# A change to a kernel

A Trainium2 kernel in raw Bass. Each change is traced through the code before it is run; then its result is given, and at the end why.

## The inputs

From the reference program:

~~~python
kernel_name = 'mk_early_fusion_d2_tok_img256_r4_3bea68'
~~~

The reference program's inputs, by name, type and shape:

~~~text
x: float32 [8, 3, 128, 128]
txt: float32 [8, 128, 64]
L0_tok_Wp: float32 [768, 64]
L0_tok_bp: float32 [64]
L0_tok_W1: float32 [2, 64]
L0_tok_b1: float32 [64]
L0_tok_W2: float32 [64, 64]
L0_tok_b2: float32 [64]
L0_attn_W_alpha: float32 [64, 64]
L0_attn_W_beta: float32 [64, 64]
L0_attn_W_unary: float32 [64, 64]
L0_attn_b_unary: float32 [64]
L0_attn_W_r: float32 [64, 64]
L0_ffn_ln1_w: float32 [64]
L0_ffn_ln2_w: float32 [64]
L0_ffn_wq: float32 [64, 64]
L0_ffn_wk: float32 [32, 64]
L0_ffn_wv: float32 [32, 64]
L0_ffn_wo: float32 [64, 64]
L0_ffn_router_w: float32 [8, 64]
L0_ffn_w1: float32 [8, 170, 64]
L0_ffn_w2: float32 [8, 64, 170]
L0_ffn_w3: float32 [8, 170, 64]
L1_attn_Wt: float32 [64, 32]
L1_attn_Wx: float32 [32, 64]
L1_attn_bh: float32 [32]
L1_attn_Wa: float32 [32, 1]
L1_attn_ba: float32 [1]
L1_ffn_Wr: float32 [64, 8]
L1_ffn_br: float32 [8]
L1_ffn_W1: float32 [8, 64, 128]
L1_ffn_b1: float32 [8, 128]
L1_ffn_W2: float32 [8, 128, 64]
L1_ffn_b2: float32 [8, 64]
L1_ffn_gamma: float32 [64]
L1_ffn_beta: float32 [64]
~~~

## The kernel

This version passes the check below. Parts that the changes do not touch are left out, as marked.

~~~python
from contextlib import ExitStack
import numpy as np
import concourse.bass as bass
from concourse import mybir
ALU = mybir.AluOpType
ACT = mybir.ActivationFunctionType
F32 = mybir.dt.float32
BF16 = mybir.dt.bfloat16
X = mybir.AxisListType.X
B = 8
CH, HW, PS = 3, 128, 16
NPS = HW // PS
NPATCH = NPS * NPS
TXT = 128
N = NPATCH + TXT
D = 64
P = N // 2
NT = 2 * B
TOK = B * N
KC = CH * PS * PS // 128
PAIRS = B // 2
CW = 2 * N
NH, NKV, HD = 4, 2, 16
NE, HID = 8, 170
HALL = NE * HID
MT = -(-HALL // 128)
MPAD = MT * 128
U = 32
IB = 128 // U
NCH = P // IB
RND = 8
FE = 128
CAP = float(-(-TOK * 5 // (4 * 8)))
NEG = -1e30
# ... lines 35 to 41 stand in the diff
ROOT = {}
_at = 0
for _name, _n in (("z1", PAIRS), ("xn", PAIRS), ("z2", 1), ("xr", PAIRS), ("z3", PAIRS), ("z4", PAIRS), ("y", PAIRS)):
    ROOT[_name] = _at
    _at += _n
W64 = {}
# ... lines 48 to 54 stand in the diff
NW64 = _at
# ... lines 56 to 74 stand in the diff
            "gmm",
            "z1", "zT_mm", "zT", "gv_mm", "v_sb", "zv_mm", "zv", "p_mm", "p_sb", "lo_mm", "hz1", "h1",
            "xn", "z2", "xT_mm", "xT", "v_mm", "vall", "qk_mm", "rope_cs", "keys", "s_mm", "nmax", "mT_mm", "mT",
            "st_mm", "p_exp", "p_sel", "sq", "mx0", "y_mm", "y_rec", "y_sb", "pr_mm", "x2",
            "xr", "rT_mm", "rT", "lg_mm", "lg_max", "lg_exp", "wp3", "wT_mm", "wT", "up0_mm", "u3", "up1_mm", "up_mm", "silu", "bw", "hh",
            "dn_mm", "ym", "ymT_mm", "h2",
# ... lines 81 to 87 stand in the diff
        eyes = sb("eyes", [128, NEYE])
        xP = sb("xP", [128, KC, B * NPATCH])
        wpT = sb("wpT", [128, KC, D])
        t66 = sb("t66", [D + 2, D])
        t3 = sb("t3", [3, D + NPATCH])
        hid = sb("hid", [D + 2, NPATCH])
        idb = sb("idb", [128, 128], BF16)
        sel = sb("sel", [128, MPAD], BF16)
        GT = sb("GT", [D, D])
        GC = sb("GC", [128, 2 * D])
        def w(name, lo=0, hi=None):
            at, n = W64[name]
            return w64[:, at + lo:at + (n if hi is None else hi)]
        def c(name):
            at, n = C128[name]
            return c128[:, at:at + n]
        ident = eyes[:, 0:128]
        H = sb("H", [P, NT, D])
        Z = sb("Z", [P, NT, D])
        Y = sb("Y", [P, NT, D])
# ... lines 108 to 116 left out
        dg = sb("dg", [P, NT])
        TA = sb("TA", [128, TOK])
# ... lines 119 to 122 left out
        Vall = sb("Vall", [P, NT, NKV, 2 * HD])
        mT = sb("mT", [128, B, N])
        mx = sb("mx", [P, B, 2, 128])
        SP_ = sb("SP_", [128, 2, 2, NH, 3 * P])
        mask = sb("mask", [P, P], BF16)
# ... lines 128 to 130 left out
        ones = sb("ones", [128, 128])
# ... lines 132 to 142 left out
        qp = sb("qp", [P, 2, B, 3, U], BF16)
        qr = sb("qr", [P, NT, U])
        kb = xP[0:3 * U, 0:3, :].rearrange("p k n -> p (k n)")
        khi = xP[0:3 * U, 3:5, :].rearrange("p k n -> p (k n)").bitcast(BF16)[:, 0:TOK]
        RH = sb("RH", [3 * U + 6, B, 2, N], BF16)
        LQ_ = sb("LQ_", [128, B, NCH, 128], BF16)
        LQ = LQ_[0:3 * U + 6]
        TH = SP_[:, :, :, :, :].rearrange("p a b c d -> p (a b c d)")[:, 0:12 * CW].rearrange("p (s j n) -> p s j n", s=4, j=3)
        AL = mT[:, 0:2, :]
        ast = sb("ast", [128, 2, 4])
        PT2 = mT[0:P, 2:4, :]
# ... lines 154 to 170 stand in the diff
            for x in dims:
                n *= x
            v = ps[0:rows, i, 0:n]
            if len(dims) == 2:
                v = v.rearrange("p (a b) -> p a b", a=dims[0])
            if len(dims) == 3:
                v = v.rearrange("p (a b c) -> p a b c", a=dims[0], b=dims[1])
            return v
        chosen = bank(7, P, 4, NT * NE).rearrange("p k (t e) -> p k t e", t=NT)
        pr, oh = chosen[:, 0], chosen[:, 1:4]
        total = bank(2, P, NT)
        def mm(out_, lhsT, rhs, start=True, stop=True, **k):
            return nc.tensor.matmul(out_, lhsT, rhs, start=start, stop=stop, **k)
        def bc(ap, n):
            return ap.unsqueeze(2).to_broadcast([ap.shape[0], ap.shape[1], n])
        def after(eng, name, n):
            if not isinstance(n, int) or n > 0:
                eng.wait_ge(S[name], n)
        block = ctx.enter_context(nc.Block())
        @block.sync
        def _(sp):
            for k in range(0, KC, 2):
                sp.dma_start(xP[:, k, :], patches[:, k, :]).then_inc(S["ld_x0"], 16)
            sp.dma_start(eyes[:, :], eye_d).then_inc(S["ld_eye"], 16)
            sp.dma_start(H[NPATCH:P, 0:NT:2, :], txt[:, 0:P - NPATCH, :].rearrange("b p d -> p b d")
                         ).then_inc(S["ld_txt"], 16)
            sp.dma_start(H[:, 1:NT:2, :], txt[:, P - NPATCH:TXT, :].rearrange("b p d -> p b d")
                         ).then_inc(S["ld_txt"], 16)
            sp.dma_start(c128[:, :], c128_d).then_inc(S["ld_c"], 16)
# ... lines 200 to 205 stand in the diff
                for half in range(2):
                    sp.dma_start(qrows[half, images].rearrange("b a p u -> p (b a) u"),
                                 qp[:, half, images, :, :].rearrange("p b a u -> p (b a) u")).then_inc(S["st_q"], 16)
                sp.wait_ge(S["st_q"], 32 * (c0 + 1))
                for b in range(2 * c0, 2 * c0 + 2):
                    for half in range(2):
                        row = 3 * U + 3 * half
                        sp.dma_start(LQ[row:row + 3, b, :, :].rearrange("o c q -> o (c q)"),
                                     qrows[half, b].rearrange("a p u -> a (p u)")).then_inc(S[f"ld_q{c0}"], 16)
            for g in range(PAIRS):
                if g < PAIRS - 1:
                    sp.wait_ge(S["y_out"], g + 1)
                else:
                    sp.wait_ge(S["y_last"], 1)
                for i in range(2):
                    sp.dma_start(out[2 * g:2 * g + 2, i * P:(i + 1) * P, :].rearrange("b p d -> p b d"),
                                 Y[:, 4 * g + i:4 * g + 4:2, :]).then_inc(S["st_out"], 16)
            sp.wait_ge(S["st_out"], 32 * PAIRS)
        @block.gpsimd
        def _(pool):
            pool.dma_start(idb[:, :], idb_d).then_inc(S["ld_b"], 16)
            pool.dma_start(sel[:, :], sel_d).then_inc(S["ld_b"], 16)
            pool.dma_start(mask[:, :], mask_d).then_inc(S["ld_b"], 16)
            pool.dma_start(RH[3 * U:3 * U + 6, :, :, :], hot_d).then_inc(S["ld_hot"], 16)
# ... lines 230 to 245 left out
            nc.gpsimd.tensor_tensor(HZ[:, :, :], H[:, :, :], Z[:, :, :], ALU.add).then_inc(S["hz1"], 1)
# ... lines 247 to 273 left out
            def with_beta(t, n):
                nc.gpsimd.tensor_tensor(H[:, t, :], H[:, t, :], c("beta")[0:P].unsqueeze(1).to_broadcast([P, n, D]),
                                        ALU.add).then_inc(S["hb"], 1)
            pool.wait_ge(S["z5"], PAIRS - 1)
            with_beta(slice(0, NT - 4), NT - 4)
            inv_root("z4", PAIRS - 1, rstd)
            pool.wait_ge(S["z5"], PAIRS)
            with_beta(slice(NT - 4, NT), 4)
            pool.wait_ge(S["hb"], 2)
            def last_sum(g):
# ... lines 284 to 286 left out
                nc.gpsimd.tensor_tensor(Y[:, t, :], Y[:, t, :], bc(rstd[:, t], D), ALU.mult).then_inc(S["y_unit"], 1)
                pool.wait_ge(S["y_unit"], g + 1)
                nc.gpsimd.tensor_tensor(Y[:, t, :], Y[:, t, :], H[:, t, :], ALU.add).then_inc(S["y_out"], 1)
# ... lines 290 to 294 left out
        def _(act):
            act.dma_start(wpT[:, :, :], wpatch).then_inc(S["ld_tok"], 16)
            act.dma_start(t66[:, :], tok66).then_inc(S["ld_tok"], 16)
            act.dma_start(t3[:, :], tok3).then_inc(S["ld_tok"], 16)
            for k in range(1, KC, 2):
                act.dma_start(xP[:, k, :], patches[:, k, :]).then_inc(S["ld_x1"], 16)
            act.dma_start(w64[:, :], w64_d).then_inc(S["ld_w64"], 16)
# ... lines 302 to 304 left out
            nc.scalar.copy(embS[:, :], bank(4, 128, B * NPATCH)).then_inc(S["emb"], 1)
# ... lines 306 to 309 left out
            nc.scalar.copy(GT[:, :], bank(3, D, D)).then_inc(S["gc_ready"], 1)
            def feature_major(dst, done, ready):
                for g in range(PAIRS):
                    act.wait_ge(done, g + 1)
                    nc.scalar.copy(dst[0:D, g * CW:(g + 1) * CW], bank(g, D, CW)).then_inc(ready, 1)
            def rows_in(q):
                act.wait_ge(S["zT_mm"], q + 1)
                nc.scalar.copy(TA[0:D, q * CW:(q + 1) * CW], bank(q, D, CW)).then_inc(S["zT"], 1)
            def values_in(q):
                act.wait_ge(S["gv_mm"], q + 1)
                nc.scalar.copy(V[:, 4 * q:4 * q + 4, :], bank(4 + q, P, 4, 2 * D)[:, :, D:2 * D]).then_inc(S["v_sb"], 1)
            def sums_in(half):
                act.wait_ge(S["zv_mm"], half + 1)
                nc.scalar.copy(ZV[:, 4 * D * half:4 * D * (half + 1)], bank(half, D, 4 * D)).then_inc(S["zv"], 1)
            def products_in(half):
                act.wait_ge(S["p_mm"], half + 1)
                nc.scalar.copy(PB[0:D, 4 * half:4 * half + 4, :], bank(2 + half, D, 4, D)).then_inc(S["p_sb"], 1)
# ... lines 327 to 338 left out
            for g in range(PAIRS):
                act.wait_ge(S["xT_mm"], g + 1)
                nc.scalar.copy(TB[0:D, g * CW:(g + 1) * CW], bank(XB[g], D, CW)).then_inc(S["xT"], 1)
            act.wait_ge(S["v_mm"], 1)
            nc.scalar.copy(Vall[:, :, :, 0:HD].rearrange("p t k e -> p (t k) e"), bank(4, P, NT * NKV, HD)).then_inc(S["vall"], 1)
            for g in range(PAIRS):
                act.wait_ge(S["mT_mm"], g + 1)
                nc.scalar.copy(mT[:, 2 * g:2 * g + 2, :].rearrange("p b n -> p (b n)"), bank(4 + g, 128, CW)).then_inc(S["mT"], 1)
# ... lines 347 to 359 left out
            for g in range(PAIRS):
                act.wait_ge(S["rT_mm"], g + 1)
                nc.scalar.copy(TA[:, g * CW:(g + 1) * CW], bank(g, 128, CW)).then_inc(S["rT"], 1)
            act.wait_ge(S["lg_max"], 1)
            nc.scalar.activation(pr, lg[:, :, :], ACT.Exp).then_inc(S["lg_exp"], 1)
            def silu_of(g, m):
                rows = min(128, HALL - 128 * m)
# ... lines 367 to 369 left out
            for m in range(MT):
                if m == EARLY:
                    act.wait_ge(S["wT_mm"], 1)
                    nc.scalar.copy(wT[:, :].rearrange("p (a b) -> p a b", a=2),
                                   ps[:, 5:7, :].bitcast(BF16)[:, :, 0:TOK // 2]).then_inc(S["wT"], 1)
                act.wait_ge(S["up0_mm"], m + 1)
                silu_of(0, m)
                if m < POOLED:
                    act.wait_ge(S["silu"], m + 1)
                    nc.scalar.copy(bw[:, m % 2, :], ps[:, 3 * (m % 2) + 1, 0:CW]).then_inc(S["u3"], 1)
            def silus(g):
                for m in range(MT):
                    act.wait_ge(S["up1_mm"], (g - 1) * MT + (m + 1))
# ... lines 383 to 389 left out
            def out_ready(g):
                act.wait_ge(S["dn_mm"], g * MT + MT)
                nc.scalar.copy(ym[:, :], bank(6, 128, N)).then_inc(S["ym"], 1)
            def attention_rows(c0):
                act.wait_ge(S["aT_mm"], c0 + 1)
                nc.scalar.copy(TB[0:D, c0 * CW:(c0 + 1) * CW], bank(7, D, CW)).then_inc(S["aT"], 1)
            def biased_keys(c0):
                act.wait_ge(S["k_mm"], c0 + 1)
                nc.scalar.activation(kb[:, c0 * CW:(c0 + 1) * CW], bank(7, 3 * U, CW), ACT.Identity,
                                     bias=c("bh")[0:3 * U]).then_inc(S["kb"], 1)
# ... lines 400 to 402 left out
            def softmax_exp(b):
                act.wait_ge(S["amax"], b + 1)
                nc.scalar.activation(AL, AL, ACT.Exp).then_inc(S["aexp"], 1)
            def tanhs(b):
                for r in range(RND):
                    act.wait_ge(S["bld_mm"], b * RND + (r + 1))
# ... lines 409 to 414 left out
                        biased_keys(2 + b // 2)
                    if r == 3 and b > 0:
                        softmax_exp(b - 1)
            for b in range(B):
                tanhs(b)
            def last_features(g):
                act.wait_ge(S["fT_mm"], g + 1)
                nc.scalar.copy(TA[:, g * CW:(g + 1) * CW], bank(FT[g], 128, CW)).then_inc(S["fT"], 1)
            last_features(0)
# ... lines 424 to 455 stand in the diff
            def link(ins, base=0):
                count[0] += 1
                ins.then_inc(S["dve"], 1)
                dve.wait_ge(S["dve"], base + count[0])
            V_ = nc.vector
            def marked(ins):
                count[0] += 1
                ins.then_inc(S["dve"], 1)
                return count[0]
            def seen(n):
                dve.wait_ge(S["dve"], n)
# ... lines 467 to 474 left out
            def variance(g):
                t = slice(4 * g, 4 * g + 4)
                V_.tensor_scalar(rstd[:, t], mv[:, t, 1], 1e-5, None, ALU.add).then_inc(S["var"], 1)
# ... lines 478 to 482 left out
            def norm(src, dst, name, chunks=range(PAIRS)):
                ready = None
                for g in chunks:
                    n_stats = stats(src, g)
                    if ready is not None:
                        dve.wait_ge(S["rstd"], ROOT[name] + ready + 1)
                        standard(src, dst, rstd, ready).then_inc(S[name], 1)
# ... lines 490 to 494 left out
                standard(src, dst, rstd, ready).then_inc(S[name], 1)
# ... lines 496 to 498 left out
            dve.wait_ge(S["ld_txt"], 32)
# ... lines 500 to 506 left out
            for g in range(PAIRS + 1):
# ... lines 508 to 512 left out
                if g:
                    seen(n_centred[g - 1])
                    dve.wait_ge(S["rstd"], ROOT["z1"] + g)
                    scaled(Z, rstd, g - 1).then_inc(S["z1"], 1)
# ... lines 517 to 532 left out
            dve.wait_ge(S["ld_w64"], 16)
# ... lines 534 to 536 left out
            V_.tensor_scalar(w64[:, r0:w31], w64[:, r0:w31], w("ln2"), None, ALU.mult).then_inc(S["lnw_ready"], 1)
            def attended(q):
# ... lines 539 to 542 left out
                V_.scalar_tensor_tensor(H[:, t, :], Y[:, t, :], 1.0 / N, HZ[:, t, :], ALU.mult, ALU.add).then_inc(S["h1"], 1)
# ... lines 544 to 548 left out
            def second_stats(g):
# ... lines 550 to 552 left out
                V_.tensor_scalar(r2[:, t], mv[:, t, 1], 1.0 + 1e-6, 1e-11, ALU.mult, ALU.add).then_inc(S["var"], 1)
                if g == PAIRS - 1:
                    V_.tensor_scalar(rstd[:, :], mv[:, :, 1], 1e-5, None, ALU.add).then_inc(S["var"], 1)
# ... lines 556 to 584 left out
            for b in range(B):
# ... lines 586 to 588 left out
                V_.tensor_reduce(head_columns(b, 1), ps[0:P, bk:bk + NH, P:3 * P], axis=X, op=ALU.max).then_inc(S["nmax"], 1)
            dve.wait_ge(S["rstd"], ROOT["z2"] + 1)
            V_.tensor_tensor(Z[:, :, :], Z[:, :, :], bc(rstd[:, :], D), ALU.mult).then_inc(S["z2"], 1)
# ... lines 592 to 641 left out
            def unweighted(m):
                rows = min(128, HALL - 128 * m)
# ... lines 644 to 646 left out
            rank = c("rank")[0:P].unsqueeze(1).to_broadcast([P, NT, NE])
# ... lines 648 to 684 left out
            def weighted_0(m):
                rows = min(128, HALL - 128 * m)
# ... lines 687 to 730 left out
            def gated(g):
                for m in range(MT):
                    rows = min(128, HALL - 128 * m)
                    bk = 3 * (m % 2)
                    if m == 0:
                        dve.wait_ge(S["hh"], g * MT)
                    dve.wait_ge(S["silu"], g * MT + (m + 1))
                    V_.tensor_tensor(bw[0:rows, m % 2, :], silu[0:rows, m % 2, :], ps[0:rows, bk + 1, 0:CW],
                                     ALU.mult).then_inc(S["bw"], 1)
                    dve.wait_ge(S["bw"], g * MT + (m + 1))
                    dve.wait_ge(S["up_mm"], g * MT + (m + 1))
# ... lines 742 to 758 left out
                    if m == 10:
                        seen(n_mean)
                        dve.wait_ge(S["rstd"], ROOT["z3"] + g)
                        scaled(Z, rstd, g - 1).then_inc(S["z3"], 1)
            dve.wait_ge(S["bw"], MT)
# ... lines 764 to 771 left out
            def shift_rows(b):
                dve.wait_ge(S["al_mm"], (b + 1) * RND // 2)
                link(V_.tensor_reduce(ast[:, :, 0], bank(6, 128, 2, N), axis=X, op=ALU.max))
                link(V_.tensor_scalar(ast[:, :, 1], ast[:, :, 0], c("ba"), None, ALU.add))
                for k in range(2):
                    last = V_.tensor_scalar(AL[:, k, :], bank(6, 128, 2, N)[:, k, :], c("ba"), ast[:, k, 1:2],
                                            ALU.add, ALU.subtract)
                last.then_inc(S["amax"], 1)
            def divide_rows(b):
# ... lines 781 to 783 left out
                V_.tensor_tensor(AL, AL, bc(ast[:, :, 3], N), ALU.mult).then_inc(S["pn"], 1)
            def key_rows(b):
                dve.wait_ge(S["pt2_mm"], b + 1)
                rows = bank(7, P, 2, 256)
# ... lines 788 to 793 left out
            def add_context(b):
                dve.wait_ge(S["c_mm"], b + 1)
                V_.tensor_tensor(H[:, 2 * b:2 * b + 2, :], bank(7, P, 2, D), H[:, 2 * b:2 * b + 2, :],
                                 ALU.add).then_inc(S["h3"], 1)
            def feature_sums(g):
                dve.wait_ge(S["fT"], g + 1)
# ... lines 800 to 808 left out
            def ffn_input(g):
# ... lines 810 to 812 left out
                V_.tensor_tensor(XR[:, t, :, :], Y[:, t, :].unsqueeze(2).to_broadcast([P, 4, 2, D]),
                                 bc(rstd[:, t], D).unsqueeze(2).to_broadcast([P, 4, 2, D]), ALU.mult).then_inc(S["z4"], 1)
                V_.tensor_tensor(Z[:, t, :], Y[:, t, :], bc(rstd[:, t], D), ALU.mult).then_inc(S["z5"], 1)
# ... lines 816 to 841 left out
            V_.tensor_scalar(ms[0:D, :], ms[0:D, :], 1.0 / N, None, ALU.mult).then_inc(S["msum"], 1)
            dve.wait_ge(S["rl_mm"], 1)
            link(V_.tensor_reduce(rs[:, 0:1], bank(7, B, NE), axis=X, op=ALU.max))
            V_.tensor_scalar(rt[:, 0, :], bank(7, B, NE), rs[:, 0:1], None, ALU.subtract).then_inc(S["rl_max"], 1)
            dve.wait_ge(S["rl_exp"], 1)
            link(V_.reciprocal(rs[:, 1:2], rs[:, 1:2]))
            V_.tensor_scalar(rt[:, 2, :], rt[:, 1, :], rs[:, 1:2], None, ALU.mult).then_inc(S["wd"], 1)
            dve.wait_ge(S["ld_mm"], 1)
            link(V_.tensor_scalar(rt[:, 5, :], bank(6, B, NE), float(N), None, ALU.mult))
            link(V_.reciprocal(rt[:, 5, :], rt[:, 5, :]))
            link(V_.tensor_scalar(rt[:, 5, :], rt[:, 5, :], CAP, 1.0, ALU.mult, ALU.min))
            link(V_.tensor_tensor(rt[:, 2, :], rt[:, 2, :], rt[:, 5, :], ALU.mult))
            link(V_.tensor_reduce(rs[:, 2:3], rt[:, 2, :], axis=X, op=ALU.max))
            V_.tensor_scalar(rt[:, 3, :], rt[:, 2, :], rs[:, 2:3], None, ALU.subtract).then_inc(S["r2max"], 1)
# ... lines 856 to 907 stand in the diff
                variance(g)
                for t in range(4 * g, 4 * g + 4):
                    last = V_.scalar_tensor_tensor(Y[:, t, :], Y[:, t, :], mv[:, t, 0:1], c("gamma")[0:P],
                                                   ALU.subtract, ALU.mult)
                last.then_inc(S["y_mean"], 1)
            dve.wait_ge(S["hb"], 2)
            dve.wait_ge(S["y_mean"], PAIRS)
            dve.wait_ge(S["rstd"], ROOT["y"] + PAIRS)
            for t in range(NT - 4, NT):
                last = V_.scalar_tensor_tensor(Y[:, t, :], Y[:, t, :], rstd[:, t:t + 1], H[:, t, :], ALU.mult, ALU.add)
            last.then_inc(S["y_last"], 1)
        @block.tensor
        def _(pe):
            pe.wait_ge(S["ld_tok"], 48)
            mm(bank(0, D, NPATCH), t3[:, 0:D], t3[:, D:]).then_inc(S["hid_mm"], 1)
            pe.wait_ge(S["ld_x0"], 16 * (KC // 2))
            pe.wait_ge(S["ld_x1"], 16 * (KC // 2))
            pe.wait_ge(S["hid"], 1)
            pe.wait_ge(S["filled"], 1)
            for k in range(KC):
                low = D * (k % 2)
                mm(ps[low:low + D, 4, 0:B * NPATCH], wpT[:, k, :], xP[:, k, :], start=(k < 2), stop=(k == KC - 1),
                   skip_group_check=True)
            mm(ps[0:D, 4, 0:B * NPATCH].rearrange("p (b n) -> p b n", b=B), t66[:, :],
               hid[:, :].unsqueeze(1).to_broadcast([D + 2, B, NPATCH]), start=False, stop=True,
               skip_group_check=True).then_inc(S["emb_mm"], 1)
            pe.wait_ge(S["emb"], 1)
            pe.wait_ge(S["ld_eye"], 16)
# ... lines 936 to 938 left out
            pe.wait_ge(S["ld_w64"], 16)
            mm(bank(1, D, D), w("Wa")[0:D], w("Wb")[0:D])
            mm(bank(2, D + 1, D), w("Wu")[0:D], w("WrT")[0:D])
            mm(bank(3, D, D), w("Wb")[0:D], w("Wa")[0:D]).then_inc(S["gmm"], 1)
            pe.wait_ge(S["ld_c"], 16)
# ... lines 944 to 949 left out
            def keep_busy(n, bk=7):
                for _ in range(n):
                    mm(bank(bk, 128, 512), idb[:, :], idb[:, :].unsqueeze(1).to_broadcast([128, 4, 128]))
# ... lines 953 to 966 left out
            def through_weights(half):
                pe.wait_ge(S["zv"], half + 1)
                mm(bank(2 + half, D, 4 * D), GT[:, :], ZV[:, 4 * D * half:4 * D * (half + 1)]).then_inc(S["p_mm"], 1)
# ... lines 970 to 975 left out
            pe.wait_ge(S["ld_b"], 48)
# ... lines 977 to 1023 left out
            def scores(b):
# ... lines 1025 to 1027 left out
                for t in range(2):
                    for h in range(NH):
                        rows, a = slice(32 * h, 32 * h + 32), (2 * b + t) * P
# ... lines 1031 to 1054 left out
            def key_scores(b):
# ... lines 1056 to 1060 left out
                for part in range(2):
                    for k in range(2):
                        for h in range(NH):
                            rows = slice(32 * h, 32 * h + 32)
                            dst = ps[0:P, h, 2 * k * P:(2 * k + 2 - k) * P]
# ... lines 1066 to 1071 left out
            def weigh(b):
                pe.wait_ge(S["p_sel"], b + 1)
                after(pe, "x2", b - 3)
                for v in range(2):
                    for k in range(2):
                        for h in range(NH):
                            weights = Vall[:, 2 * b + k, h // 2, :] if v == 0 else ones[0:P, 0:32]
                            last = mm(ps[32 * h:32 * h + 32, 4 + b % 4, v * N + k * P:(v + 1) * N], weights,
                                      PT[:, b % 2, h, 2 * k * P:(2 * k + 2 - k) * P], start=(v == 0 and k == 0), stop=(k == 1),
                                      skip_group_check=True)
# ... lines 1082 to 1122 left out
            def up(g, m):
                rows = min(128, HALL - 128 * m)
# ... lines 1125 to 1133 left out
            def spread_weights(g, m):
                rows = min(128, HALL - 128 * m)
# ... lines 1136 to 1138 left out
            def down(g, m):
                rows = min(128, HALL - 128 * m)
# ... lines 1141 to 1143 left out
                w2 = c("w2").rearrange("p (m d) -> p m d", m=MT)[0:rows, m, :]
# ... lines 1145 to 1153 left out
            for m in range(MT):
                if m == 1:
                    pe.wait_ge(S["lg_max"], 1)
                if m == EARLY:
                    pe.wait_ge(S["wp3"], 1)
                    pe.wait_ge(S["ld_b"], 48)
                    for t in range(NT):
                        dst = ps[:, 5 + t // 8, :].bitcast(BF16)[:, (t % 8) * P:(t % 8 + 1) * P]
# ... lines 1162 to 1173 left out
            def attention_input(c0):
                pe.wait_ge(S["z3"], c0 + 1)
# ... lines 1176 to 1178 left out
            def attention_keys(c0):
                pe.wait_ge(S["aT"], c0 + 1)
                mm(bank(7, 3 * U, CW), w("wx"), TB[:, c0 * CW:(c0 + 1) * CW]).then_inc(S["k_mm"], 1)
            def attention_products(c0):
                pe.wait_ge(S["kb"], c0 + 1)
# ... lines 1184 to 1215 left out
            pe.wait_ge(S["ld_hot"], 16)
            pe.wait_ge(S["ld_rep"], 16 * B)
            was = c("was").rearrange("p (r u) -> p r u", r=RND)
# ... lines 1219 to 1225 left out
            def contract(b, r):
                pe.wait_ge(S["tanh"], b * RND + (r + 2))
# ... lines 1228 to 1286 left out
                            pe.wait_ge(S["aT"], PAIRS)
                        if b == 3:
                            pe.wait_ge(S["kb"], PAIRS)
                        keys_first(b - 1)
            for b in range(B):
                image(b)
            def last_transposes(g):
                pe.wait_ge(S["z4"], g + 1)
                for t in range(4):
# ... lines 1296 to 1380 stand in the diff
            L1_attn_Wx, L1_attn_bh, L1_attn_Wa, L1_attn_ba, L1_ffn_Wr, L1_ffn_br, L1_ffn_W1, L1_ffn_b1,
            L1_ffn_W2, L1_ffn_b2, L1_ffn_gamma, L1_ffn_beta):
    f = np.float32
    a = np.asarray
    def zeros(*s):
        return np.zeros(s, f)
    xp = a(x).reshape(B, CH, NPS, PS, NPS, PS).transpose(1, 3, 5, 0, 2, 4).reshape(KC, 128, B * NPATCH)
    d = {"patches": xp.transpose(1, 0, 2), "wpatch": a(L0_tok_Wp).reshape(KC, 128, D).transpose(1, 0, 2),
         "txt": a(txt)}
    wq, wk = a(L0_ffn_wq), a(L0_ffn_wk)
    def heads(wt, per, halves):
        o = zeros(D, 128)
        for h in range(NH):
            rows = wt[(h // per) * HD:(h // per + 1) * HD]
            for n, swap in enumerate(halves):
                at = 32 * h + n * HD
                o[:, at:at + HD] = (np.concatenate([rows[HD // 2:], rows[:HD // 2]]) if swap else rows).T
        return o
    def rows128(top, below=None):
        o = zeros(128, top.shape[1])
        o[:D] = top
        if below is not None:
            o[D:D + len(below)] = below
# ... lines 1404 to 1418 stand in the diff
    xy = np.stack([gx.ravel(), gy.ravel(), np.full(NPATCH, NPS - 1)]).astype(f) / f(NPS - 1)
    d["tok3"] = np.concatenate([np.concatenate([a(L0_tok_W1), a(L0_tok_b1)[None]]), xy], 1)
    inv = 1.0 / 10000.0 ** (np.arange(0, HD, 2, dtype=f) / HD)
    ang = np.outer(np.concatenate([inv, inv]).astype(f), np.arange(N, dtype=f)).astype(f)
    half = 2 * NH
    cos = np.tile(np.cos(ang), (half, 1))
    sin = np.tile(np.sin(ang) * np.where(np.arange(HD) < HD // 2, -1, 1)[:, None], (half, 1))
    first = (np.arange(128) % 32 < HD)[:, None]
    i = np.arange(P)
    d["mask"] = np.where(i[None] > i[:, None], NEG, 0).astype(f)
    wo = zeros(128, D)
    for h in range(NH):
        wo[32 * h:32 * h + HD] = a(L0_ffn_wo).T[HD * h:HD * (h + 1)]
    w2 = zeros(MPAD, D)
    w2[:HALL] = a(L0_ffn_w2).transpose(0, 2, 1).reshape(HALL, D)
    was = zeros(IB, U, RND, IB * RND)
    for r in range(RND):
        for q in range(IB):
            was[q, :, r, IB * r + q] = a(L1_attn_Wa)[:, 0]
    d["eye"] = np.concatenate([np.eye(128, dtype=f), np.tile(np.eye(D, dtype=f), (2, 1))], 1)
    cc = {"qtab": np.where(first, cos, sin), "cos": cos, "sin": sin,
          "neg": np.broadcast_to(np.where(np.arange(128) % 32 == 0, -1, 0)[:, None], (128, P)),
# ... lines 1441 to 1448 stand in the diff
    owner[:HALL] = np.arange(HALL) // HID
    sel = zeros(128, MPAD)
    for at in (0, 64):
        sel[at:at + 3 * NE] = np.concatenate([owner[None] == np.arange(NE)[:, None]] * 3)
    d["sel"] = sel
    halves = (np.tile(np.eye(U), (3, IB * NCH)) * 0x3F80).astype(np.uint16)
    d["rep"] = halves.view(f)
    hot = np.zeros((2, 3, B, 2, N), f)
    hot[0, :, :, 0], hot[1, :, :, 1] = 1, 1
    d["hot"] = hot.reshape(6, B, 2, N)
    return {k: np.ascontiguousarray(v) for k, v in d.items()}
def kernel(**inputs):
# ... lines 1461 to 1465 left out
    for name in _ARGS:
        arrays[f"in_{name}_dram"] = d[name]
        args.append(nc.dram_tensor(f"in_{name}_dram", d[name].shape, mybir.dt.from_np(d[name].dtype),
                                   kind="ExternalInput").ap())
    args.append(nc.dram_tensor("out_dram", (B, N, D), F32, kind="ExternalOutput").ap())
# ... lines 1471 to 1473 left out
~~~

## The check

Each version is built for the chip and then run in the instruction-level simulator with its race detector on. The run must end, and the outputs must be finite and agree with the reference within bounds. A version can fail by a data race, a semaphore race, a deadlock, NaN or inf, wrong values, a read of memory that it has not written, or a refusal by the build. The simulator fills memory that was never written with NaN and refuses most reads of bytes that still belong to an earlier tile.

## Change 1, to the kernel above

~~~diff
--- before.py
+++ after.py
@@ -35,7 +35,6 @@
 EARLY = 7
 POOLED = 6
 FT = (3, 4, 5, 6)
-EAGER = 8
 QK = (5, 0)
 XB = (0, 1, 3, 3)
 FILLS = 13
@@ -48,7 +47,7 @@
 _at = 0
 for _name, _n in (("Wa", D), ("Wb", D), ("Wu", D + 1), ("WrT", D), ("ln1", 1),
                   ("q", 128), ("k", 128), ("ks", 128), ("v", NKV * HD),
-                  ("rw", NE), ("w13", HALL), ("e1", NE // 2 * FE), ("ln2", 1),
+                  ("rw", NE), ("w13", HALL), ("ln2", 1),
                   ("wt", U), ("wx", 3 * U), ("wr", NE)):
     W64[_name] = (_at, _n)
     _at += _n
@@ -56,19 +55,20 @@
 C128 = {}
 _at = 0
 for _name, _n in (("qtab", N), ("cos", N), ("sin", N), ("neg", P), ("rank", NE), ("wo", D),
-                  ("w2", MT * D), ("was", RND * U), ("ba", 1), ("bh", 1), ("b1", NE), ("gamma", D), ("beta", D),
-                  ("e2", NE * D), ("b2", NE)):
+                  ("w2", MT * D), ("was", RND * U), ("ba", 1), ("bh", 1), ("gamma", D), ("beta", D)):
     C128[_name] = (_at, _n)
     _at += _n
 NC128 = _at
 NEYE = 128 + D
-def early_fusion(nc, patches, wpatch, txt, w64_d, tok66, tok3, eye_d, c128_d, idb_d, sel_d, rep_d, mask_d, hot_d, out):
+ET = FE + D + 2
+NEX = NE * ET + D + NE
+def early_fusion(nc, patches, wpatch, txt, w64_d, tok66, tok3, eye_d, c128_d, idb_d, sel_d, rep_d, mask_d, hot_d, experts_d, out):
     qrows = nc.dram_tensor("qrows", (2, B, 3, P, U), BF16, kind="Internal").ap()
     with ExitStack() as ctx:
         def sb(name, shape, dt=F32):
             return ctx.enter_context(nc.sbuf_tensor(name, shape, dt))
         S = {n: ctx.enter_context(nc.semaphore(n)) for n in (
-            "ld_x0", "ld_x1", "ld_txt", "ld_eye", "ld_w64", "ld_c", "ld_tok", "ld_b", "ld_hot", "ld_rep", "st_q", "ld_q0", "ld_q1", "ld_q2", "ld_q3", "st_out",
+            "ld_x0", "ld_x1", "ld_txt", "ld_eye", "ld_w64", "ld_c", "ld_tok", "ld_b", "ld_hot", "ld_ex", "ld_rep", "st_q", "ld_q0", "ld_q1", "ld_q2", "ld_q3", "st_out",
             "filled", "gc_ready", "gt_ready", "lnw_ready",
             "dve", "var", "rstd", "fo",
             "hid_mm", "hid", "emb_mm", "emb", "embT", "h0",
@@ -81,7 +81,7 @@
             "z3", "aT_mm", "aT", "q_mm", "q_read", "k_mm", "qp", "kb", "kp", "bld_mm", "tanh", "al_mm", "amax", "aexp", "pn",
             "pt2_mm", "pt2", "c_mm", "h3",
             "z4", "fT_mm", "fT", "msum", "rl_mm", "rl_max", "rl_exp", "ld_mm", "r2max", "r2exp", "p_less", "e2exp",
-            "wd", "idx", "z5", "hb", "dg", "wB_mm", "wbc", "w2s", "b2", "e1_mm", "gelu", "e2_mm", "oT",
+            "wd", "z5", "hb", "dg", "idx", "wk_mm", "wbc", "wdT_mm", "wdT", "take_mm", "w1s", "w2s", "e1_mm", "gelu",
             "o_mm", "y_mean", "y_unit", "y_out", "y_last")}
         w64 = sb("w64", [128, NW64])
         c128 = sb("c128", [128, NC128])
@@ -154,17 +154,19 @@
         ms = sb("ms", [128, B])
         rt = sb("rt", [B, 16, NE])
         rs = sb("rs", [B, 24])
-        dgw = Vall[0:B].rearrange("p t k e -> p (t k e)")[:, 0:B * NE]
-        wb2 = sb("wb2", [128, B, NE])
-        b2rows = sb("b2rows", [128, PAIRS])
-        wBC = sb("wBC", [128, B, NE])
+        EX = sb("EX", [128, NEX])
         m8 = sb("m8", [B, 8])
         i8 = sb("i8", [B, 8], mybir.dt.uint32)
-        W2S = SP_[:, :, :, :, :].rearrange("p a b c d -> p (a b c d)")[:, 0:B * NE * D].rearrange(
-            "p (b e d) -> p b e d", b=B, e=NE)
-        G1 = LQ_[:, :, :, :].rearrange("p b c q -> p (b c q)").bitcast(F32).rearrange(
-            "p (g e n) -> p g e n", g=PAIRS, e=NE)
-        oT = mT[:, 4:6, :]
+        chosen8 = sb("chosen8", [B, 2, NE])
+        dgw = sb("dgw", [B, B, 2])
+        wdT = sb("wdT", [NE, B])
+        wBC = sb("wBC", [128, B, 2])
+        b1s = sb("b1s", [128, PAIRS, 2, 2])
+        flat_sp = SP_[:, :, :, :, :].rearrange("p a b c d -> p (a b c d)")
+        W1S = flat_sp[:, 0:B * FE].rearrange("p (b f) -> p b f", b=B)
+        W2S = flat_sp[:, B * FE:B * FE + 2 * B * D].rearrange("p (g k i d) -> p g k i d", g=PAIRS, k=2, i=2)
+        G1 = LQ_[:, :, :, :].rearrange("p b c q -> p (b c q)").bitcast(F32)[:, 0:2 * TOK].rearrange(
+            "p (g k i n) -> p g k i n", g=PAIRS, k=2, i=2)
         ps = ctx.enter_context(nc.psum_tensor("ps", [128, 8, 512], F32))
         def bank(i, rows, *dims):
             n = 1
@@ -200,6 +202,7 @@
             chunks = LQ[0:3 * U, :, :, :].rearrange("p b c q -> p b (c q)").bitcast(F32)
             for b in range(B):
                 sp.dma_start(chunks[:, b, :], rep_d).then_inc(S["ld_rep"], 16)
+            sp.dma_start(EX[:, :], experts_d).then_inc(S["ld_ex"], 16)
             for c0 in range(PAIRS):
                 images = slice(2 * c0, 2 * c0 + 2)
                 sp.wait_ge(S["qp"], c0 + 1)
@@ -424,32 +427,34 @@
             softmax_exp(B - 1)
             last_features(1)
             last_features(2)
-            def gelus(numbers):
-                for n in numbers:
-                    c0, e = n // NE, n % NE
-                    act.wait_ge(S["e1_mm"], n + 1)
-                    nc.scalar.activation(G1[:, 2 * c0:2 * c0 + 2, e, :], ps[:, 2 * (n % 3):2 * (n % 3) + 2, 0:CW], ACT.Gelu,
-                                         bias=c("b1")[:, e:e + 1]).then_inc(S["gelu"], 1)
-            gelus(range(EAGER))
             last_features(PAIRS - 1)
             act.wait_ge(S["rl_max"], 1)
             nc.scalar.activation(rt[:, 1, :], rt[:, 0, :], ACT.Exp, accum_out=rs[:, 1:2]).then_inc(S["rl_exp"], 1)
             act.wait_ge(S["r2max"], 1)
             nc.scalar.activation(rt[:, 4, :], rt[:, 3, :], ACT.Exp, accum_out=rs[:, 3:4]).then_inc(S["r2exp"], 1)
             act.wait_ge(S["p_less"], 1)
-            nc.scalar.activation(rt[:, 13, :], rt[:, 13, :], ACT.Exp).then_inc(S["e2exp"], 1)
-            def token_rows(g):
-                if g == 0:
-                    act.wait_ge(S["b2"], 1)
-                act.wait_ge(S["e2_mm"], g + 1)
-                after(act, "o_mm", g - 1)
-                nc.scalar.activation(oT[:, g % 2, :], bank(6 + g % 2, 128, N), ACT.Identity, bias=b2rows[:, g:g + 1]
-                                     ).then_inc(S["oT"], 1)
-            gelus(range(EAGER, 2 * NE - 2))
-            token_rows(0)
-            gelus(range(2 * NE - 2, 2 * NE))
-            for g in range(1, PAIRS):
-                token_rows(g)
+            nc.scalar.activation(rt[:, 14, 0:2], rt[:, 13, 0:2], ACT.Exp, accum_out=rs[:, 12:13]).then_inc(S["e2exp"], 1)
+            nc.scalar.activation(rt[:, 15, 0:2], rt[:, 13, 0:2], ACT.Gelu)
+            def taken_rows(g):
+                act.wait_ge(S["take_mm"], g + 1)
+                for k in range(2):
+                    rows = slice(D * k, D * k + D)
+                    nc.scalar.copy(W1S[rows, 2 * g:2 * g + 2, :],
+                                   ps[rows, 4 + k, 0:2 * ET].rearrange("p (i x) -> p i x", i=2)[:, :, 0:FE]
+                                   ).then_inc(S["w1s"], 1)
+            def gelus(g):
+                for i in range(2):
+                    act.wait_ge(S["e1_mm"], 4 * g + 2 * i + 2)
+                    if i == 0:
+                        act.wait_ge(S["w2s"], g + 1)
+                    for k in range(2):
+                        nc.scalar.activation(G1[:, g, k, i, :], ps[:, 2 * i + k, 0:N], ACT.Gelu,
+                                             bias=b1s[:, g, k, i:i + 1]).then_inc(S["gelu"], 1)
+            taken_rows(0)
+            for g in range(PAIRS):
+                if g < PAIRS - 1:
+                    taken_rows(g + 1)
+                gelus(g)
         @block.vector
         def _(dve):
             count = [0]
@@ -856,52 +861,43 @@
             dve.wait_ge(S["r2exp"], 1)
             link(V_.reciprocal(rs[:, 3:4], rs[:, 3:4]))
             link(V_.tensor_scalar(rt[:, 7, :], rt[:, 4, :], rs[:, 3:4], None, ALU.mult))
-            def first_max8(src, dst, s):
-                link(V_.tensor_reduce(s, src, axis=X, op=ALU.max))
-                link(V_.tensor_scalar(dst, src, s, None, ALU.is_equal))
-                link(V_.tensor_tensor(dst, dst, c("rank")[0:B], ALU.mult))
-                link(V_.tensor_reduce(rs[:, 4:5], dst, axis=X, op=ALU.max))
-                link(V_.tensor_scalar(dst, dst, rs[:, 4:5], None, ALU.is_equal))
             link(V_.max(m8[:, :], rt[:, 7, :]))
+            V_.tensor_scalar(rt[:, 13, 0:2], m8[:, 0:2], m8[:, 0:1], None, ALU.subtract).then_inc(S["p_less"], 1)
             V_.max_index(i8[:, :], m8[:, :], rt[:, 7, :]).then_inc(S["idx"], 1)
-            link(V_.tensor_reduce(rs[:, 7:8], rt[:, 7, :], axis=X, op=ALU.max))
-            V_.tensor_scalar(rt[:, 13, :], rt[:, 7, :], rs[:, 7:8], None, ALU.subtract).then_inc(S["p_less"], 1)
-            first_max8(rt[:, 7, :], rt[:, 8, :], rs[:, 5:6])
-            link(V_.scalar_tensor_tensor(rt[:, 9, :], rt[:, 8, :], -2.0, rt[:, 7, :], ALU.mult, ALU.add))
-            first_max8(rt[:, 9, :], rt[:, 10, :], rs[:, 6:7])
-            link(V_.tensor_tensor(rt[:, 11, :], rt[:, 8, :], rt[:, 10, :], ALU.add))
+            dve.wait_ge(S["idx"], 1)
+            V_.tensor_tensor(chosen8[:, :, :], i8[:, 0:2].unsqueeze(2).to_broadcast([B, 2, NE]),
+                             EX[0:B, NE * ET + D:NEX].unsqueeze(1).to_broadcast([B, 2, NE]), ALU.is_equal)
             dve.wait_ge(S["e2exp"], 1)
-            link(V_.tensor_tensor(rt[:, 11, :], rt[:, 11, :], rt[:, 13, :], ALU.mult))
-            link(V_.tensor_reduce(rs[:, 12:13], rt[:, 11, :], axis=X, op=ALU.add))
-            link(V_.reciprocal(rs[:, 12:13], rs[:, 12:13]))
-            link(V_.tensor_scalar(rt[:, 12, :], rt[:, 11, :], rs[:, 12:13], None, ALU.mult))
-            eye = ident[0:B, 0:B]
-            V_.tensor_tensor(dgw.rearrange("p (b e) -> p b e", b=B), rt[:, 12, :].unsqueeze(1).to_broadcast([B, B, NE]),
-                             bc(eye, NE), ALU.mult).then_inc(S["dg"], 1)
-            dve.wait_ge(S["wB_mm"], 1)
-            V_.tensor_copy(wBC[:, :, :], bank(7, 128, B, NE)).then_inc(S["wbc"], 1)
+            link(V_.reciprocal(rs[:, 13:14], rs[:, 12:13]))
+            link(V_.tensor_scalar(rt[:, 12, 0:2], rt[:, 14, 0:2], rs[:, 13:14], None, ALU.mult))
+            V_.tensor_tensor(dgw[:, :, :], rt[:, 12, 0:2].unsqueeze(1).to_broadcast([B, B, 2]),
+                             bc(ident[0:B, 0:B], 2), ALU.mult).then_inc(S["dg"], 1)
+            link(V_.tensor_tensor(chosen8[:, :, :], chosen8[:, :, :], bc(rt[:, 12, 0:2], NE), ALU.mult))
+            V_.tensor_tensor(rt[:, 11, :], chosen8[:, 0, :], chosen8[:, 1, :], ALU.add).then_inc(S["dg"], 1)
+            dve.wait_ge(S["wk_mm"], 1)
+            V_.tensor_copy(wBC[:, :, :], bank(7, 128, B, 2)).then_inc(S["wbc"], 1)
+            dve.wait_ge(S["wdT_mm"], 1)
+            V_.tensor_copy(wdT[:, :], ps[0:NE, 6, 0:B]).then_inc(S["wdT"], 1)
             dve.wait_ge(S["wbc"], 1)
-            def scale_weights(b):
-                V_.tensor_tensor(W2S[:, b, :, :], c("e2").rearrange("p (e d) -> p e d", e=NE),
-                                 bc(wBC[:, b, :], D), ALU.mult).then_inc(S["w2s"], 1)
-            scale_weights(0)
-            n_products = marked(V_.tensor_tensor(wb2[:, :, :], wBC[:, :, :], c("b2").unsqueeze(1).to_broadcast([128, B, NE]),
-                                                 ALU.mult))
-            scale_weights(1)
-            seen(n_products)
-            V_.tensor_reduce(b2rows[0:D, :], wb2[0:D, 0:B:2, :], axis=X, op=ALU.add)
-            V_.tensor_reduce(b2rows[D:128, :], wb2[D:128, 1:B:2, :], axis=X, op=ALU.add).then_inc(S["b2"], 1)
-            for b in range(2, B):
-                scale_weights(b)
+            def scale_experts(g):
+                dve.wait_ge(S["take_mm"], g + 1)
+                dve.wait_ge(S["w1s"], 2 * g + 2)
+                taken = ps[:, 4:6, 0:2 * ET].rearrange("p k (i x) -> p k i x", i=2)
+                V_.tensor_copy(b1s[:, g, :, :], taken[:, :, :, FE + D])
+                V_.tensor_tensor(W2S[:, g, :, :, :], taken[:, :, :, FE:FE + D],
+                                 wBC[:, 2 * g:2 * g + 2, :].rearrange("p i k -> p k i").unsqueeze(3).to_broadcast([128, 2, 2, D]),
+                                 ALU.mult).then_inc(S["w2s"], 1)
+            for g in range(2):
+                scale_experts(g)
             dve.wait_ge(S["z5"], PAIRS)
             def with_residual(g):
                 dve.wait_ge(S["o_mm"], g + 1)
-                V_.tensor_tensor(Y[:, 4 * g:4 * g + 4, :].rearrange("p (i h) d -> p i h d", i=2),
-                                 Z[:, 4 * g:4 * g + 4, :].rearrange("p (i h) d -> p i h d", i=2),
-                                 ps[0:P, 6 + g % 2, N:N + 4 * D].rearrange("p (h i d) -> p i h d", h=2, i=2), ALU.add
+                V_.tensor_tensor(Y[:, 4 * g:4 * g + 4, :], Z[:, 4 * g:4 * g + 4, :], bank(6 + g % 2, P, 4, D), ALU.add
                                  ).then_inc(S["fo"], 1)
             for g in range(PAIRS):
                 with_residual(g)
+                if g < 2:
+                    scale_experts(g + 2)
                 dve.wait_ge(S["fo"], g + 1)
                 seen(stats(Y, g))
                 seen(moments(g))
@@ -1296,85 +1292,78 @@
                     last = nc.tensor.transpose(bank(FT[g], 128, 4, P)[:, t, :],
                                                XR[:, 4 * g + t, :, :].rearrange("p a d -> p (a d)"), ident[0:P, 0:P])
                 last.then_inc(S["fT_mm"], 1)
-            def hidden(n, i):
-                e, g = n % NE, n // NE * 2 + i
-                if i == 0:
-                    after(pe, "gelu", n - 2)
-                pe.wait_ge(S["fT"], g + 1)
-                k = e % 2
-                made = mm(ps[:, 2 * (n % 3) + i, 0:CW], w("e1", e // 2 * FE, (e // 2 + 1) * FE)[64 * k:64 * k + 64],
-                          TA[64 * k:64 * k + 64, g * CW:(g + 1) * CW])
-                if i == 1:
-                    made.then_inc(S["e1_mm"], 1)
-            def step(n):
-                hidden(n - 1, 1)
-                if n < 2 * NE:
-                    hidden(n, 0)
-            def mix(g, experts):
-                if experts[0] == 0:
-                    after(pe, "fo", g - 1)
-                    pe.wait_ge(S["w2s"], 2 * g + 2)
-                pe.wait_ge(S["gelu"], g // 2 * NE + experts[-1] + 1)
-                for e in experts:
-                    for i in range(2):
-                        last = mm(ps[64 * i:64 * i + 64, 6 + g % 2, 0:N], W2S[:, 2 * g + i, e, :],
-                                  G1[:, g, e, i * N:(i + 1) * N],
-                                  start=(e == 0), stop=(e == NE - 1), skip_group_check=True)
-                if experts[-1] == NE - 1:
-                    last.then_inc(S["e2_mm"], 1)
-            def mixed_to_tokens(g):
-                pe.wait_ge(S["oT"], g + 1)
-                for t in range(2):
-                    last = nc.tensor.transpose(ps[0:P, 6 + g % 2, N + 2 * D * t:N + 2 * D * (t + 1)],
-                                               oT[:, g % 2, t * P:(t + 1) * P], ident)
+            def take(g):
+                pe.wait_ge(S["idx"], 1)
+                if g == 0:
+                    pe.wait_ge(S["ld_ex"], 16)
+                    pe.wait_ge(S["fT"], PAIRS)
+                picks = []
+                for b in (2 * g, 2 * g + 1):
+                    _, pick = nc.values_load_multi_w_load_instructions(
+                        i8[b:b + 1, 0:2], engines=[mybir.EngineType.PE], min_val=0, max_val=NE - 1,
+                        skip_runtime_bounds_check_because="a column's number of the NE compared")
+                    picks.append(pick)
+                after(pe, "w2s", g)
+                for i in range(2):
+                    for k in range(2):
+                        last = mm(ps[:, 4 + k, i * ET:i * ET + ET - 1], ident, EX[:, bass.ds(picks[i][k] * ET, ET - 1)])
+                last.then_inc(S["take_mm"], 1)
+            def hidden(g):
+                pe.wait_ge(S["w1s"], 2 * g + 2)
+                for i in range(2):
+                    after(pe, "gelu", 4 * g + 2 * i - 2)
+                    for k in range(2):
+                        rows = slice(D * k, D * k + D)
+                        mm(ps[:, 2 * i + k, 0:N], W1S[rows, 2 * g + i, :],
+                           TA[rows, (2 * g + i) * N:(2 * g + i + 1) * N]).then_inc(S["e1_mm"], 1)
+            def mix(g):
+                pe.wait_ge(S["wdT"], 1)
+                pe.wait_ge(S["w2s"], g + 1)
+                after(pe, "fo", g - 1)
+                dst = bank(6 + g % 2, P, 2, 2, D)
+                for i in range(2):
+                    mm(dst[:, i], wdT[:, 2 * g + i:2 * g + i + 1].to_broadcast([NE, P]),
+                       EX[0:NE, NE * ET:NE * ET + D].unsqueeze(1).to_broadcast([NE, 2, D]),
+                       start=True, stop=False, skip_group_check=True)
+                    pe.wait_ge(S["gelu"], 4 * g + 2 * i + 2)
+                    for t in range(2):
+                        for k in range(2):
+                            last = mm(dst[:, i, t], G1[:, g, k, i, t * P:(t + 1) * P], W2S[:, g, k, i, :],
+                                      start=False, stop=(k == 1), skip_group_check=True)
                 last.then_inc(S["o_mm"], 1)
             contract(B - 1, RND - 2)
             last_transposes(0)
             last_transposes(1)
             values(B - 2)
             last_transposes(2)
-            hidden(0, 0)
-            step(1)
             keys_first(B - 1)
-            step(2)
             values(B - 1)
-            pe.wait_ge(S["fT"], PAIRS - 1)
-            for n in range(3, EAGER + 1):
-                step(n)
+            keep_busy(12, 0)
             last_transposes(PAIRS - 1)
+            keep_busy(4, 0)
             pe.wait_ge(S["msum"], 1)
             mm(bank(7, B, NE), ms[:, :], w("wr")).then_inc(S["rl_mm"], 1)
-            step(EAGER + 1)
+            keep_busy(6, 0)
             pe.wait_ge(S["wd"], 1)
             mm(bank(6, B, NE), ones[0:B, 0:B], rt[:, 2, :]).then_inc(S["ld_mm"], 1)
-            step(EAGER + 2)
-            keep_busy(16, 7)
-            step(EAGER + 3)
-            pe.wait_ge(S["idx"], 1)
-            vals = []
-            for b in range(B):
-                _, v = nc.values_load_multi_w_load_instructions(i8[b:b + 1, 0:2], engines=[mybir.EngineType.PE], min_val=0, max_val=NE - 1,
-                           skip_runtime_bounds_check_because="the index is of one of NE columns")
-                vals.append(v)
-            mm(ps[0:128, 6, 400:464], ident, c128[:, bass.ds(vals[3][1] * 64, 64)])
+            keep_busy(9, 0)
+            take(0)
             pe.wait_ge(S["dg"], 1)
-            mm(bank(7, 128, B * NE), ones[0:B, :], dgw).then_inc(S["wB_mm"], 1)
-            step(EAGER + 4)
-            step(EAGER + 5)
-            mix(0, range(NE))
-            step(EAGER + 6)
-            step(EAGER + 7)
-            step(EAGER + 8)
-            mix(1, range(NE))
-            mixed_to_tokens(0)
-            mix(2, range(NE - 2))
-            mixed_to_tokens(1)
-            mix(2, range(NE - 2, NE))
-            mix(3, range(NE // 2))
-            mixed_to_tokens(2)
-            mix(3, range(NE // 2, NE))
-            mixed_to_tokens(3)
-_ARGS = ("patches", "wpatch", "txt", "w64", "tok66", "tok3", "eye", "c128", "idb", "sel", "rep", "mask", "hot")
+            mm(bank(7, 128, 2 * B), ones[0:B, :], dgw[:, :, :].rearrange("p b k -> p (b k)")).then_inc(S["wk_mm"], 1)
+            pe.wait_ge(S["dg"], 2)
+            mm(ps[0:NE, 6, 0:B], rt[:, 11, :], ident[0:B, 0:B]).then_inc(S["wdT_mm"], 1)
+            hidden(0)
+            take(1)
+            hidden(1)
+            mix(0)
+            take(2)
+            hidden(2)
+            mix(1)
+            take(3)
+            hidden(3)
+            mix(2)
+            mix(3)
+_ARGS = ("patches", "wpatch", "txt", "w64", "tok66", "tok3", "eye", "c128", "idb", "sel", "rep", "mask", "hot", "experts")
 def _layout(x, txt, L0_tok_Wp, L0_tok_bp, L0_tok_W1, L0_tok_b1, L0_tok_W2, L0_tok_b2, L0_attn_W_alpha,
             L0_attn_W_beta, L0_attn_W_unary, L0_attn_b_unary, L0_attn_W_r, L0_ffn_ln1_w, L0_ffn_ln2_w, L0_ffn_wq,
             L0_ffn_wk, L0_ffn_wv, L0_ffn_wo, L0_ffn_router_w, L0_ffn_w1, L0_ffn_w2, L0_ffn_w3, L1_attn_Wt,
@@ -1404,15 +1393,23 @@
         return o
     w1, w3 = (a(x).reshape(HALL, D).T for x in (L0_ffn_w1, L0_ffn_w3))
     ln1, ln2 = (a(x)[:, None] for x in (L0_ffn_ln1_w, L0_ffn_ln2_w))
-    e1 = a(L1_ffn_W1).transpose(1, 0, 2)
+    experts = zeros(128, NEX)
+    each = experts[:, 0:NE * ET].reshape(128, NE, ET)
+    each[:, :, 0:FE] = np.concatenate([a(L1_ffn_W1).transpose(1, 0, 2)] * 2)
+    each[:, :, FE:FE + D] = a(L1_ffn_W2).transpose(1, 0, 2)
+    each[:, :, FE + D] = a(L1_ffn_b1).T
+    experts[:, 0:NE * ET] = each.reshape(128, NE * ET)
+    experts[0:NE, NE * ET:NE * ET + D] = a(L1_ffn_b2)
+    experts[:, NE * ET + D:] = np.arange(NE, dtype=f)
+    d["experts"] = experts
     cols = {"Wa": a(L0_attn_W_alpha), "Wb": a(L0_attn_W_beta),
             "Wu": np.concatenate([a(L0_attn_W_unary), a(L0_attn_b_unary)[:, None]], 1), "WrT": a(L0_attn_W_r).T,
             "ln1": ln1, "ln2": ln2,
             "q": heads(wq, 1, (0, 1)), "k": heads(wk, NH // NKV, (0, 0)), "ks": heads(wk, NH // NKV, (1, 1)), "v": a(L0_ffn_wv).T, "rw": a(L0_ffn_router_w).T,
             "w13": w1,
             "wt": a(L1_attn_Wt), "wx": np.concatenate([a(L1_attn_Wx).T] * 3, 1),
-            "e1": e1[:, 0::2].reshape(D, NE // 2 * FE), "wr": a(L1_ffn_Wr)}
-    below = {"w13": w3, "e1": e1[:, 1::2].reshape(D, NE // 2 * FE), "ln2": ln2, "wr": a(L1_ffn_br).reshape(1, NE)}
+            "wr": a(L1_ffn_Wr)}
+    below = {"w13": w3, "ln2": ln2, "wr": a(L1_ffn_br).reshape(1, NE)}
     d["w64"] = np.concatenate([rows128(cols[n], below.get(n)) for n in W64], 1)
     d["tok66"] = np.concatenate([a(L0_tok_W2), a(L0_tok_b2)[None], a(L0_tok_bp)[None]])
     gx, gy = np.meshgrid(np.arange(NPS), np.arange(NPS), indexing="ij")
@@ -1441,8 +1438,7 @@
           "rank": np.broadcast_to(np.arange(NE, 0, -1).astype(f), (128, NE)), "wo": wo,
           "w2": w2.reshape(MT, 128, D).transpose(1, 0, 2).reshape(128, MT * D), "was": was.reshape(128, RND * U),
           "ba": np.broadcast_to(a(L1_attn_ba), (128, 1)), "bh": np.concatenate([a(L1_attn_bh)] * 4)[:, None],
-          "b1": a(L1_ffn_b1).T, "gamma": np.broadcast_to(a(L1_ffn_gamma), (128, D)), "beta": np.broadcast_to(a(L1_ffn_beta), (128, D)),
-          "e2": a(L1_ffn_W2).transpose(1, 0, 2).reshape(FE, NE * D), "b2": np.tile(a(L1_ffn_b2).T, (2, 1))}
+          "gamma": np.broadcast_to(a(L1_ffn_gamma), (128, D)), "beta": np.broadcast_to(a(L1_ffn_beta), (128, D))}
     d["c128"] = np.concatenate([cc[n] for n in C128], 1).astype(f)
     d["idb"] = np.eye(128).astype(f)
     owner = np.full(MPAD, -1)
~~~

### Trace

1. The diff in its order.
- Constants: EAGER goes. `e1` leaves w64; `b1`, `e2`, `b2` leave c128. ET=194 and NEX=8·194+64+8=1624 arrive.
- Semaphores: `ld_ex`, `wk_mm`, `wdT_mm`, `wdT`, `take_mm`, `w1s` are new.
- Buffers: EX [128,1624], chosen8, dgw, wdT, wBC [128,8,2], b1s; W1S and W2S in SP_; a smaller G1 in LQ_.
- Sync: one DMA into EX, raising `ld_ex`.
- ACT: `taken_rows` and the new `gelus`.
- DVE: top-2 through `max`/`max_index`, `chosen8`, `scale_experts`, a new residual.
- PE: `take`, `hidden`, `mix` and a new order.
- Host: the `experts` array.

2. Shapes and aliases. W1S is 8·128=1024 floats at SP_ 0, and W2S is 4·2·2·64=1024 at 1024, ending at 2048 of 4608. G1 is 4·2·2·192=3072 floats, equal to `2*TOK`. P=96, so NCH=24 and LQ_ holds 12288 floats. The last tenants of SP_ and LQ_, TH and LQ, were operands of PE work issued before `take(0)`. The first writes of the new tenants wait on `take_mm` or `e1_mm`, and MATMULs complete in program order. EX adds 6496 bytes, while w64 and c128 lose 2048 and 2112; the growth is small and other buffers are left out, so no total can be formed.

3. Host layout against slices. Each expert has W1 at 0:128 (twice down the rows), W2 at 128:192 and b1 at column 192. `take` copies ET-1=193 columns, 0 to 192. For i=1 it writes 194 to 386 of bank 4+k. Reads take 0:FE, FE:FE+D and FE+D, all written. Columns 193 and 387 are never read. Column range NE*ET+D to NEX is 1616:1624 and holds 0..7 for the comparison; b2 is at 1552:1616 on rows 0:8.

4. PSUM banks 4 and 5. `take(0)` waits `fT`≥4, which closes the FT readers. ACT reads after `take_mm`≥g+1. DVE waits `w1s`≥2g+2 before reading the same banks. `take(g)` waits `w2s`≥g. For g=1: `w2s`=1 implies `w1s`≥2, so both readers of round 0 are finished. For g=3, `w2s`=3 does the same. No collision here.

5. Banks 0 to 3. `contract(B-1, RND-2)` waits `tanh`≥64, so all tanh rounds precede `keep_busy(12, 0)`. `hidden(g)` then waits `gelu`≥4g+2i-2. For g=1, i=0 that is 2, both reads of banks 0 and 1; i=1 gives 4, banks 2 and 3. For g=3 the waits are 10 and 12. Each row half of a pair goes to its own bank.

6. Banks 6 and 7. `wk_mm` writes bank 7 after `dg`≥1, long after the `rl_max` read in DVE order. `wdT_mm` writes bank 6 after `dg`≥2. `mix(0)` waits `wdT`≥1, closing the bank 6 read; bank 7's `wbc` copy precedes `w2s`. `mix(2)` waits `fo`≥1 and `mix(3)` waits `fo`≥2. In a `mix`, i=0 opens with start=True and finishes its two t and two k before i=1's start=True clears the bits. The Trainium skill's PSUM page says a clear removes bits, not data, so image 0's finished sums survive.

7. Is there a cycle? PE: take0, hidden0, take1 (`w2s`≥1), hidden1 (`gelu`≥2, 4), mix0, take2 (`w2s`≥2), hidden2 (6, 8), mix1, take3 (`w2s`≥3), hidden3, mix2, mix3. ACT takes rows 1 before gelus(0), and `take(1)` needs only scale_experts(0). DVE scales 0 and 1 before the first residual. scale_experts(2) follows residual 0, which needs mix0, already issued before take3. scale_experts(3) follows residual 1, which needs mix1. `mix(3)` waits `w2s`≥4, reachable. Every count closes.

8. The selection chain on DVE. `link(V_.max(...))` orders m8 before both users. `max_index` raises `idx`, and `dve.wait_ge(S["idx"], 1)` precedes the use of i8. The unlinked write of chosen8 is followed by two linked instructions; the wait on the later ones covers the earlier one on this strict FIFO engine before chosen8 is multiplied. `rt[:, 14, 0:2]` and `rs[:, 12:13]` come from ACT under `e2exp`. These operands are ordered.

9. EX has more than one consumer. Who waits for its load? The writer is `sp.dma_start(EX[:, :], experts_d).then_inc(S["ld_ex"], 16)`. The only printed wait is PE's `pe.wait_ge(S["ld_ex"], 16)` in `take` for g==0. It covers the moving operands of `take` and, in PE order, the b2 rows in `mix`. DVE reads `EX[0:B, NE*ET+D:NEX]` in the `is_equal` that writes chosen8, after waiting only on its own `idx`.

10. Could an earlier wait cover that read transitively? PE reaches `ld_ex` in `take(0)` after `idx`≥1. The DVE wait between `idx` and the comparison is none; the next, `e2exp`, stands after the comparison and comes from ACT, which has not waited for `take_mm` by then. Everything DVE heard earlier from PE was raised before PE waited on `ld_ex`. The name is new, so no unchanged left-out line can wait on it.

11. Does the sync queue supply the order? It later issues the qrows DMAs and waits `st_q`, and PE work depends on `ld_q0` to `ld_q3`. Those are other DMAs' semaphores. The Trainium skill's DMA page states that completion is not FIFO per issuing engine and that only the DMA's full increment means its data landed. So finished later transfers do not establish that EX landed. The DMA write to EX rows 0:8, columns 1616:1624, and the DVE read have nothing between them.

12. Weighing. The load is issued far earlier in time, so the simulated values are probably right and NaN unlikely; the missing order is independent of timing. Banks, counts and aliases otherwise close. The expected first failure is a race between the EX load and the `is_equal` read. The remaining doubt is whether the detector credits queue order.

Verdict before the run: it fails with a data race (chance of passing: 12 in 100).

### Result

The version passed the check. It also gave the right result on a Trainium2 chip.

## Why change 1 passed

A near version failed with a data race:

~~~text
PsumBankConflict: PSUM bank conflict (core 0): Activation READ(ps) and the earlier PE WRITE(ps) both use PSUM bank 2, partitions 0-31, and nothing orders them: the earlier instruction is PE instruction #1651 and engine Activation is only synchronized with PE instructions through #1650.
Prior Instruction I-4107 :  PE Matmult out=[dt.float32@ps_set+1216:[[4096, 128], [1, 192]]] in=[dt.float32@TA_set+1344:[[1536, 64], [1, 192]], dt.float32@SP__set+896:[[4608, 64], [1, 128]]] start_tensor_calc=True stop_tensor_calc=True tile_size=(64, 128) tile_position=(0, 0)  update:S[e1_mm]++1
[cut]
~~~

From that version to this one (the hunks that bear on the fault; 2 others are left out):

~~~diff
--- before.py
+++ after.py
@@ -449,5 +449,5 @@
                         act.wait_ge(S["w2s"], g + 1)
                     for k in range(2):
-                        nc.scalar.activation(G1[:, g, k, i, :], ps[:, 2 * (g % 2) + k, i * N:(i + 1) * N], ACT.Gelu,
+                        nc.scalar.activation(G1[:, g, k, i, :], ps[:, 2 * i + k, 0:N], ACT.Gelu,
                                              bias=b1s[:, g, k, i:i + 1]).then_inc(S["gelu"], 1)
             taken_rows(0)
@@ -1294,19 +1294,26 @@
                 last.then_inc(S["fT_mm"], 1)
             def take(g):
+                pe.wait_ge(S["idx"], 1)
                 if g == 0:
                     pe.wait_ge(S["ld_ex"], 16)
                     pe.wait_ge(S["fT"], PAIRS)
+                picks = []
+                for b in (2 * g, 2 * g + 1):
+                    _, pick = nc.values_load_multi_w_load_instructions(
+                        i8[b:b + 1, 0:2], engines=[mybir.EngineType.PE], min_val=0, max_val=NE - 1,
+                        skip_runtime_bounds_check_because="a column's number of the NE compared")
+                    picks.append(pick)
                 after(pe, "w2s", g)
                 for i in range(2):
                     for k in range(2):
-                        last = mm(ps[:, 4 + k, i * ET:i * ET + ET - 1], ident, EX[:, bass.ds(picks[2 * g + i][k] * ET, ET - 1)])
+                        last = mm(ps[:, 4 + k, i * ET:i * ET + ET - 1], ident, EX[:, bass.ds(picks[i][k] * ET, ET - 1)])
                 last.then_inc(S["take_mm"], 1)
             def hidden(g):
                 pe.wait_ge(S["w1s"], 2 * g + 2)
-                after(pe, "gelu", 4 * (g - 1))
                 for i in range(2):
+                    after(pe, "gelu", 4 * g + 2 * i - 2)
                     for k in range(2):
                         rows = slice(D * k, D * k + D)
-                        mm(ps[:, 2 * (g % 2) + k, i * N:(i + 1) * N], W1S[rows, 2 * g + i, :],
+                        mm(ps[:, 2 * i + k, 0:N], W1S[rows, 2 * g + i, :],
                            TA[rows, (2 * g + i) * N:(2 * g + i + 1) * N]).then_inc(S["e1_mm"], 1)
             def mix(g):
~~~

The riskiest place is the pair of GELU banks. ACT's `act.wait_ge(S["e1_mm"], 4 * g + 2 * i + 2)` releases image i=0 while PE may already be writing i=1. For g=3 that wait is 14.

The near version placed both images in bank `2 * (g % 2) + k` and separated them only by columns `i * N:(i + 1) * N`. The PE write in its message sits at ps 1216 = 2·512 + 192, from TA 1344 = 7·192: g=3, i=1, k=0, the fifteenth `e1_mm`. The unordered Activation read of bank 2 is likely the i=0, k=0 GELU. Disjoint columns do not help: the message and the Trainium skill's PSUM page both judge by bank and partitions.

Now `ps[:, 2 * i + k, 0:N]` puts i=0 in banks 0 and 1, and i=1 in banks 2 and 3. Reuse is held by `after(pe, "gelu", 4 * g + 2 * i - 2)`: for g=3 it waits 10, then 12, exactly the reads of the same banks in round 2.

The EX read on DVE likely holds through SP. The EX load precedes the qrows stores on one queue, and SP waits `st_q` at `32 * (c0 + 1)` before loading the LQ rows that the attention work consumes.

The trace in hindsight. Step 11 went wrong, and with it step 12's "missing order" and the verdict; step 10's statements hold, but its search was too narrow. Step 11 took "completion is not FIFO per issuing engine" to mean that no later DMA on the queue can vouch for EX.

The DMA page says more: each semaphore increment is strongly ordered and lands only after every earlier write from that SDMA engine. Its counterexample is a later k=1 DMA. Here EX spans 128 partitions and each `qrows` store 96, and the page gives k=16 for both. A full `st_q` count therefore covers EX on all 16 engines.

The route runs from `sp.wait_ge(S["st_q"], 32 * (c0 + 1))` through the `ld_q0` to `ld_q3` loads into PE's attention products, `tanh`, and on to the DVE chain that ends at `idx`. Step 10 looked only at PE's own `ld_ex` wait. Whether the detector credits exactly this rule is not shown.

Step 5 counted the reuse waits correctly but never tested ACT's i=0 read against PE's i=1 write in the same round, the near version's fault.

To carry over. When a consumer lacks its own wait on a DMA load, check whether a later DMA on the same queue, using all the engines of the first, was awaited to its full count on a path to that consumer. When PSUM outputs are repacked, test each early-released read against the next write by bank, not by column.
